# A change to a kernel

A Trainium2 kernel in Tile for eight cores. Each change is traced through the code before it is run; then its result is given, and at the end why.

## The inputs

From the reference program:

~~~python
kernel_name = 'mk_seq_postln_d1_jaxref_r4_c38f5d'
~~~

The reference program's inputs, by name, type and shape, before any split over the cores:

~~~text
L0_attn_q: bfloat16 [8, 1024, 256]
L0_attn_in_proj_weight: bfloat16 [768, 256]
L0_attn_in_proj_bias: bfloat16 [768]
L0_attn_out_w: bfloat16 [256, 256]
L0_attn_out_b: bfloat16 [256]
L0_attn_rel_pe: bfloat16 [129, 16]
L0_ffn_w1: bfloat16 [1024, 256]
L0_ffn_b1: bfloat16 [1024]
L0_ffn_w2: bfloat16 [256, 1024]
L0_ffn_b2: bfloat16 [256]
~~~

## The kernel

This version passes the check below.

~~~python
from concourse import bass, mybir
BF = mybir.dt.bfloat16
F32 = mybir.dt.float32
ACT = mybir.ActivationFunctionType
ALU = mybir.AluOpType
AX = mybir.AxisListType
ET = mybir.EngineType
NCH = 4
EPS = 1e-5
SHIFT = 32.0
LAG = 3
def input_shard_spec():
    return {"L0_attn_q": (("core_a", "core_b", "hbm"), None, None)}
def kernel(tc, ins, outs):
    nc = tc.nc
    out = outs[0]
    x_d = ins["L0_attn_q"]
    from contextlib import ExitStack
    with ExitStack() as ctx:
        cst = ctx.enter_context(tc.tile_pool(name="cst", bufs=1))
        wrk = ctx.enter_context(tc.tile_pool(name="wrk", bufs=2))
        ppool = ctx.enter_context(tc.tile_pool(name="pp", bufs=6))
        ps = ctx.enter_context(tc.tile_pool(name="ps", bufs=3, space=bass.MemoryType.PSUM))
        pso = ctx.enter_context(tc.tile_pool(name="pso", bufs=1, space=bass.MemoryType.PSUM))
        ctx.enter_context(tc.manual_schedule(engines={ET.PE, ET.Activation, ET.DVE, ET.Pool, ET.SP}))
        def S(dt=F32, shape=(128, 2, 512)):
            return ps.tile(list(shape), dt, tag="S", name="S")
        def MI(dt=F32, shape=(128, 512)):
            return pso.tile(list(shape), dt, tag="MI", name="MI")
        xn_t = cst.tile([128, 8, 256], BF, name="xn_t")
        xr = x_d[:, :, :].rearrange("o (t p) e -> p (o t) e", p=128)
        win = cst.tile([128, 6, 256], BF, name="win")
        wr = ins["L0_attn_in_proj_weight"][:, :].rearrange("(t p) e -> p t e", p=128)
        bin_d = ins["L0_attn_in_proj_bias"]
        pe_d = ins["L0_attn_rel_pe"]
        binq = cst.tile([128, 6], BF, name="binq")
        pe2 = cst.tile([2, 8, 16], BF, name="pe2")
        pe_n = cst.tile([128, 16], BF, name="pe_n")
        bv = cst.tile([128, 256], BF, name="bv")
        wo_n = cst.tile([128, 2, 256], BF, name="wo_n")
        w1_n = cst.tile([128, 8, 256], BF, name="w1_n")
        w2_n = cst.tile([128, 2, 1024], BF, name="w2_n")
        b1 = cst.tile([128, 8], BF, name="b1")
        b2 = cst.tile([128, 256], BF, name="b2")
        wo_p = cst.tile([128, 2, 16, 32], BF, name="wo_p")
        nc.scalar.dma_start(out=win[:, 0:3:2, :], in_=wr[:, 0:3:2, :])
        nc.sync.dma_start(out=xn_t[:, 0:4, :], in_=xr[:, 0:4, :])
        nc.sync.dma_start(out=xn_t[:, 4:8, :], in_=xr[:, 4:8, :])
        nc.scalar.dma_start(out=binq[:], in_=bin_d[:].rearrange("(t p) -> p t", p=128), allow_slow_non_contiguous=True)
        for i in range(2):
            nc.scalar.dma_start(out=pe2[i:i + 1, :, :], in_=pe_d[128 * i:128 * i + 1, :].unsqueeze(1).to_broadcast([1, 8, 16]))
        nc.sync.dma_start(out=pe_n[:], in_=pe_d[0:128, :])
        nc.sync.dma_start(out=win[:, 4:6, :], in_=wr[:, 4:6, :])
        nc.sync.dma_start(out=bv[:], in_=bin_d[512:768].partition_broadcast(128))
        nc.sync.dma_start(out=win[:, 1:4:2, :], in_=wr[:, 1:4:2, :])
        zt = cst.tile([128, 512], BF, name="zt")
        nc.vector.memset(zt[:], 0.0)
        ident = cst.tile([128, 128], BF, name="ident")
        nc.gpsimd.memset(ident[:], 0.0)
        nc.gpsimd.affine_select(out=ident[:], in_=ident[:], pattern=[[-1, 128]], compare_op=ALU.not_equal,
                                fill=1.0, base=0, channel_multiplier=1)
        hm = cst.tile([128, 8], F32, name="hm")
        nc.gpsimd.memset(hm[:], 1.0)
        nc.gpsimd.affine_select(out=hm[:], in_=hm[:], pattern=[[-16, 8]], compare_op=ALU.is_ge,
                                fill=0.0, base=0, channel_multiplier=1)
        nc.gpsimd.affine_select(out=hm[:], in_=hm[:], pattern=[[16, 8]], compare_op=ALU.is_ge,
                                fill=0.0, base=15, channel_multiplier=-1)
        vaug = cst.tile([128, 8, 16, 32], BF, name="vaug")
        nc.vector.memset(vaug[:], 0.0)
        nc.vector.memset(vaug[:, :, :, 16:17], 1.0)
        rs = cst.tile([128, 2, 8, 16], BF, name="rs")
        nc.gpsimd.memset(rs[:], 0.0)
        for rg in range(4):
            nc.gpsimd.affine_select(out=rs[:], in_=rs[:], pattern=[[-16, 2], [0, 8], [-1, 16]],
                                    compare_op=ALU.not_equal, fill=1.0, base=-32 * rg, channel_multiplier=1)
        m8 = cst.tile([128, 32, 8], BF, name="m8")
        nc.gpsimd.memset(m8[:], 1.0)
        nc.gpsimd.affine_select(out=m8[:], in_=m8[:], pattern=[[0, 32], [-16, 8]], compare_op=ALU.is_ge,
                                fill=0.0, base=0, channel_multiplier=1)
        nc.gpsimd.affine_select(out=m8[:], in_=m8[:], pattern=[[0, 32], [16, 8]], compare_op=ALU.is_ge,
                                fill=0.0, base=15, channel_multiplier=-1)
        seld = cst.tile([128, 4, 32], BF, name="seld")
        nc.gpsimd.memset(seld[:], 0.0)
        nc.gpsimd.affine_select(out=seld[:], in_=seld[:], pattern=[[-32, 4], [0, 32]], compare_op=ALU.not_equal,
                                fill=1.0, base=-16, channel_multiplier=1)
        halfc = cst.tile([128, 2], F32, name="halfc")
        nc.gpsimd.memset(halfc[:], -0.5)
        nc.gpsimd.memset(wo_p[:], 0.0)
        nc.sync.dma_start(out=wo_n[:], in_=ins["L0_attn_out_w"][:, :].rearrange("(t p) e -> p t e", p=128))
        nc.gpsimd.tensor_copy(out=wo_p[:, :, :, 0:16], in_=wo_n[:].rearrange("p t (h d) -> p t h d", d=16))
        warm = MI()
        for _ in range(8):
            nc.tensor.matmul(warm[:], lhsT=zt[:, 0:128], rhs=zt[:], start=True, stop=True)
        winT = cst.tile([128, 2, 768], BF, name="winT")
        winT4 = winT[:].rearrange("p k (t j) -> p k t j", j=128)
        xT = cst.tile([128, 2, 1024], BF, name="xT")
        qT = [cst.tile([128, 1024], BF, name=f"qT{h}") for h in range(2)]
        kT = [[cst.tile([128, 1024], BF, name=f"kT{h}_{v}") for v in range(3)] for h in range(2)]
        wt = cst.tile([128, 376], BF, name="wt")
        pepad = cst.tile([16, 392], BF, name="pepad")
        kb = cst.tile([128, 2, 3], F32, name="kb")
        qbs, qbds, onorm = {}, {}, {}
        def tr_win(ts, t_, ev):
            for k in range(2):
                for n, t in enumerate(ts):
                    o = (k * 2 + n) * 128
                    nc.tensor.transpose(t_[:, o:o + 128], win[:, t, k * 128:(k + 1) * 128], ident[:])
            d = ts[1] - ts[0]
            ev(out=winT4[:, :, ts[0]:ts[1] + 1:d, :], in_=t_[:, 0:512].rearrange("p (k n j) -> p k n j", k=2, n=2))
        def tr_x(th):
            t_ = S(BF, (128, 2048))
            for k in range(2):
                for n in range(4):
                    o = (k * 4 + n) * 128
                    nc.tensor.transpose(t_[:, o:o + 128], xn_t[:, th * 4 + n, k * 128:(k + 1) * 128], ident[:])
                ev = (nc.vector.tensor_copy, nc.scalar.copy)[k]
                ev(out=xT[:, k, th * 512:(th + 1) * 512], in_=t_[:, k * 512:(k + 1) * 512])
        def proj(t, n, dst):
            for k in range(2):
                nc.tensor.matmul(dst, lhsT=winT[:, k, t * 128:(t + 1) * 128],
                                 rhs=xT[:, k, n * 512:(n + 1) * 512], start=(k == 0), stop=(k == 1))
        def q_evac(h, n, src):
            nc.vector.tensor_scalar(out=qT[h][:, n * 512:(n + 1) * 512], in0=src,
                                    scalar1=binq[:, h:h + 1], scalar2=0.25, op0=ALU.add, op1=ALU.mult)
        def mkqbd(c, h):
            q_ = wrk.tile([128, 8, 256], BF, tag="qbd", name="qbd", bufs=3)
            qbds[(c, h)] = q_
            for g in range(8):
                nc.vector.tensor_scalar(out=q_[:, g, :], in0=qT[h][:, c * 256:(c + 1) * 256], scalar1=hm[:, g:g + 1],
                                        scalar2=None, op0=ALU.mult)
        def mkqb(c, h, rg):
            if rg == 0:
                qbs[(c, h)] = wrk.tile([128, 8, 256], BF, tag="qb", name="qb", bufs=3)
            p_ = MI()
            for pp in range(2):
                nc.tensor.matmul(p_[:, pp * 256:(pp + 1) * 256],
                                 lhsT=rs[32 * rg:32 * rg + 32, pp, :, :].rearrange("p a b -> p (a b)"),
                                 rhs=qT[h][32 * rg:32 * rg + 32, c * 256:(c + 1) * 256], start=True, stop=True)
            m8b = m8[:].rearrange("p a b -> p (a b)").unsqueeze(1).to_broadcast([128, 2, 256])
            nc.vector.tensor_tensor(out=qbs[(c, h)][:, 2 * rg:2 * rg + 2, :], in0=p_[:].rearrange("p (a i) -> p a i", a=2),
                                    in1=m8b, op=ALU.mult)
        t_ = S(BF, (128, 2048))
        tr_win((0, 2), t_, nc.scalar.copy)
        tr_x(0)
        tr_x(1)
        e_ = MI()
        nc.tensor.matmul(e_[:, 0:2], lhsT=pe2[:].rearrange("p h d -> p (h d)"), rhs=ident[0:2, 0:2], start=True, stop=True)
        edge = cst.tile([128, 2], F32, name="edge")
        nc.vector.tensor_copy(out=edge[:], in_=e_[:, 0:2])
        for h in range(2):
            nc.vector.tensor_copy(out=kb[:, h, 0:1], in_=binq[:, 2 + h:3 + h])
            for v in range(2):
                nc.vector.tensor_tensor(out=kb[:, h, 1 + v:2 + v], in0=binq[:, 2 + h:3 + h], in1=edge[:, v:v + 1], op=ALU.add)
        q_ = MI()
        proj(0, 0, q_[:])
        q_evac(0, 0, q_[:])
        k_ = S()
        for n in range(2):
            proj(2, n, k_[:, n, :])
        mkqbd(0, 0)
        nc.scalar.activation(out=kT[0][2][:, 512:1024], in_=k_[:, 1, :], func=ACT.Identity, bias=kb[:, 0, 2:3], scale=1.0)
        nc.scalar.activation(out=kT[0][2][:, 0:512], in_=k_[:, 0, :], func=ACT.Identity, bias=kb[:, 0, 2:3], scale=1.0)
        t_ = S(BF, (128, 2048))
        tr_win((4, 5), t_, nc.vector.tensor_copy)
        nc.scalar.activation(out=kT[0][0][:], in_=k_[:].rearrange("p a b -> p (a b)"), func=ACT.Identity, bias=kb[:, 0, 0:1], scale=1.0)
        woT = cst.tile([128, 4, 256], BF, name="woT")
        w1T = cst.tile([128, 2, 1024], BF, name="w1T")
        w2T = cst.tile([128, 8, 256], BF, name="w2T")
        al1 = cst.tile([128, 8], F32, name="al1")
        al2 = cst.tile([128, 2], F32, name="al2")
        b1f = cst.tile([128, 8], F32, name="b1f")
        sg1 = cst.tile([128, 8, 256], BF, name="sg1")
        sg2 = cst.tile([128, 2, 1024], BF, name="sg2")
        def mkv(tp):
            p_ = MI()
            for b in range(2):
                for k in range(2):
                    nc.tensor.matmul(p_[:, b * 256:(b + 1) * 256], lhsT=xT[:, k, (2 * tp + b) * 128:(2 * tp + b + 1) * 128],
                                     rhs=winT[:, k, 512:768], start=(k == 0), stop=(k == 1))
            for b in range(2):
                nc.vector.tensor_tensor(out=vaug[:, 2 * tp + b, :, 0:16],
                                        in0=p_[:, b * 256:(b + 1) * 256].rearrange("p (h d) -> p h d", d=16),
                                        in1=bv[:].rearrange("p (h d) -> p h d", d=16), op=ALU.add)
        def mkwt():
            t_ = MI(BF, (128, 1024))
            nc.tensor.transpose(t_[0:16, 0:128], pe_n[:], ident[:])
            nc.vector.tensor_copy(out=pepad[:, 128:256], in_=t_[0:16, 0:128])
            nc.vector.tensor_copy(out=pepad[:, 0:128], in_=edge[0:16, 0:1].to_broadcast([16, 128]))
            nc.vector.tensor_copy(out=pepad[:, 256:392], in_=edge[0:16, 1:2].to_broadcast([16, 136]))
            for r in range(8):
                nc.sync.dma_start(out=wt[16 * r:16 * r + 16, :], in_=pepad[:, 8 - r:8 - r + 376])
            late_loads()
        def late_loads():
            nc.sync.dma_start(out=wo_p[:, :, 0, 16:17], in_=ins["L0_attn_out_b"][:].rearrange("(t p o) -> p t o", p=128, o=1),
                              allow_slow_non_contiguous=True)
            nc.sync.dma_start(out=w1_n[:], in_=ins["L0_ffn_w1"][:, :].rearrange("(t p) e -> p t e", p=128))
            nc.sync.dma_start(out=w2_n[:], in_=ins["L0_ffn_w2"][:, :].rearrange("(t p) e -> p t e", p=128))
            nc.sync.dma_start(out=b1[:], in_=ins["L0_ffn_b1"][:].rearrange("(t p) -> p t", p=128), allow_slow_non_contiguous=True)
            nc.sync.dma_start(out=b2[:], in_=ins["L0_ffn_b2"][:].partition_broadcast(128))
        def mktrw(ts):
            t_ = MI(BF, (128, 1024))
            tr_win(ts, t_, nc.vector.tensor_copy)
        def mkq(h, n):
            q_ = MI()
            proj(h, n, q_[:])
            q_evac(h, n, q_[:])
        def mkk1(n):
            k_ = MI()
            proj(3, n, k_[:])
            sl = slice(n * 512, (n + 1) * 512)
            nc.vector.tensor_scalar(out=kT[1][0][:, sl], in0=k_[:], scalar1=kb[:, 1, 0:1], scalar2=None, op0=ALU.add)
            for v in (2, 1):
                nc.vector.tensor_scalar(out=kT[1][v][:, sl], in0=kT[1][0][:, sl], scalar1=edge[:, v - 1:v], scalar2=None, op0=ALU.add)
        def mkk0lo():
            nc.vector.tensor_scalar(out=kT[0][1][:], in0=kT[0][0][:], scalar1=edge[:, 0:1], scalar2=None, op0=ALU.add)
        def sign_of(dst, src):
            f = "p a b -> p (a b)"
            nc.vector.tensor_scalar(out=dst[:].rearrange(f), in0=src[:].rearrange(f), scalar1=3e38, scalar2=1.0, op0=ALU.mult, op1=ALU.min)
            nc.vector.tensor_scalar(out=dst[:].rearrange(f), in0=dst[:].rearrange(f), scalar1=-1.0, scalar2=None, op0=ALU.max)
        def prep_al1():
            nc.vector.tensor_reduce(out=al1[:], in_=w1_n[:], axis=AX.X, op=ALU.add, apply_absolute_value=True)
            nc.vector.tensor_scalar(out=al1[:], in0=al1[:], scalar1=1.0 / 256, scalar2=None, op0=ALU.mult)
            nc.vector.tensor_copy(out=b1f[:], in_=b1[:])
        def prep_al2():
            nc.vector.tensor_reduce(out=al2[:], in_=w2_n[:], axis=AX.X, op=ALU.add, apply_absolute_value=True)
            nc.vector.tensor_scalar(out=al2[:], in0=al2[:], scalar1=1.0 / 1024, scalar2=None, op0=ALU.mult)
        def scale_sg2():
            for t in range(2):
                nc.vector.tensor_scalar(out=sg2[:, t, :], in0=sg2[:, t, :], scalar1=al2[:, t:t + 1], scalar2=None, op0=ALU.mult)
        def mkwoT():
            t_ = MI(BF, (128, 1024))
            for q in range(4):
                for t in range(2):
                    nc.tensor.transpose(t_[:, (q * 2 + t) * 128:(q * 2 + t + 1) * 128],
                                        wo_p[:, t, 4 * q:4 * q + 4, :].rearrange("p a b -> p (a b)"), ident[:])
            nc.vector.tensor_copy(out=woT[:].rearrange("p q e -> p (q e)"), in_=t_[:])
        def mkw1T(k):
            t_ = MI(BF, (128, 1024))
            for m in range(8):
                nc.tensor.transpose(t_[:, m * 128:(m + 1) * 128], sg1[:, m, k * 128:(k + 1) * 128], ident[:])
            nc.vector.tensor_copy(out=w1T[:, k, :], in_=t_[:])
        def mkw2T(mh):
            t_ = MI(BF, (128, 1024))
            for m in range(4):
                for t in range(2):
                    nc.tensor.transpose(t_[:, (m * 2 + t) * 128:(m * 2 + t + 1) * 128],
                                        sg2[:, t, (mh * 4 + m) * 128:(mh * 4 + m + 1) * 128], ident[:])
            nc.vector.tensor_copy(out=w2T[:, mh * 4:mh * 4 + 4, :].rearrange("p m d -> p (m d)"), in_=t_[:])
        def far_units(c, hf, jb, v, w0, w):
            def mk(t):
                def score():
                    s_ = S()
                    for b in range(2):
                        rg = 2 * t + b
                        nc.tensor.matmul(s_[:, b, 0:2 * w], lhsT=kT[hf][v][32 * rg:32 * rg + 32, jb * 128:(jb + 1) * 128],
                                         rhs=qbds[(c, hf)][32 * rg:32 * rg + 32, 2 * rg:2 * rg + 2, w0:w0 + w], start=True, stop=True)
                    p_ = ppool.tile([128, 2, 512], BF, tag="P", name="P")
                    nc.scalar.activation(out=p_[:, :, 0:2 * w], in_=s_[:, :, 0:2 * w], func=ACT.Exp, bias=-SHIFT)
                    segs = [(2 * (2 * t + b) + pp, p_[:, b, pp * w:(pp + 1) * w]) for b in range(2) for pp in range(2)]
                    return [(jb, w0, w, segs)]
                return score
            return [mk(0), mk(1)]
        def near_unit(c, hf, subs):
            def score():
                s_ = S()
                n = len(subs)
                for b, (jb, s, v) in enumerate(subs):
                    nc.tensor.matmul(s_[:, b, :], lhsT=kT[hf][v][:, jb * 128:(jb + 1) * 128],
                                     rhs=qbds[(c, hf)][:, :, s * 64:s * 64 + 64], start=True, stop=(v != 0))
                    if v == 0:
                        sv = s_[:, b, :].rearrange("p (h i) -> p h i", i=64)
                        for g in range(8):
                            o = jb * 128 - (c * 256 + s * 64 + 8 * g) + 184
                            nc.tensor.matmul(sv[:, :, 8 * g:8 * g + 8], lhsT=wt[:, o:o + 128],
                                             rhs=qbs[(c, hf)][:, :, s * 64 + 8 * g:s * 64 + 8 * g + 8], start=False, stop=(g == 7))
                p_ = ppool.tile([128, 2, 512], BF, tag="P", name="P")
                nc.scalar.activation(out=p_[:, 0:n, :], in_=s_[:, 0:n, :], func=ACT.Exp, bias=-SHIFT)
                return [(jb, s * 64, 64, [(h, p_[:, b, h * 64:(h + 1) * 64]) for h in range(8)]) for b, (jb, s, v) in enumerate(subs)]
            return score
        def plan(c, hf):
            near, far = [], []
            for jb in range(7, -1, -1):
                if jb == 2 * c - 1:
                    near.append((jb, 0, 0))
                    far += far_units(c, hf, jb, 1, 64, 192)
                elif jb == 2 * c:
                    near += [(jb, 0, 0), (jb, 1, 0), (jb, 2, 0), (jb, 3, 1)]
                elif jb == 2 * c + 1:
                    near += [(jb, 0, 2), (jb, 1, 0), (jb, 2, 0), (jb, 3, 0)]
                elif jb == 2 * c + 2:
                    near.append((jb, 3, 0))
                    far += far_units(c, hf, jb, 2, 0, 192)
                else:
                    far += far_units(c, hf, jb, 1 if jb < 2 * c else 2, 0, 256)
            ns = [near_unit(c, hf, near[i:i + 2]) for i in range(0, len(near), 2)]
            if c == 0:
                return far[:10] + [u for p in zip(far[10:], ns) for u in p] + ns[len(far) - 10:]
            res = []
            while far or ns:
                res += far[:2] + ns[:1]
                far, ns = far[2:], ns[1:]
            return res
        class Acc:
            pass
        def av(acc, entry):
            for jb, w0, w, segs in entry:
                if acc.o is None:
                    acc.o = pso.tile([128, 2, 256], F32, tag="O", name="O")
                for h, ap in segs:
                    cg, qd = h % 4, h // 4
                    nc.tensor.matmul(acc.o[32 * cg:32 * cg + 32, qd, w0:w0 + w], lhsT=vaug[:, jb, acc.hf * 8 + h, :], rhs=ap,
                                     start=cg not in acc.started, stop=False, skip_group_check=True)
                    acc.started.add(cg)
        def osb_copy(acc):
            acc.osb = wrk.tile([128, 512], BF, tag="osb", name="osb")
            nc.vector.tensor_copy(out=acc.osb[:], in_=acc.o[:].rearrange("p a b -> p (a b)"))
        def normalise(acc):
            d_ = MI()
            nc.tensor.matmul(d_[:], lhsT=seld[:].rearrange("p a b -> p (a b)"), rhs=acc.osb[:], start=True, stop=True)
            rec = wrk.tile([128, 512], F32, tag="rec", name="rec")
            nc.vector.reciprocal(out=rec[:], in_=d_[:])
            on = wrk.tile([128, 2, 256], BF, tag=f"on{acc.hf}", name=f"on{acc.hf}")
            nc.vector.tensor_tensor(out=on[:].rearrange("p a b -> p (a b)"), in0=acc.osb[:], in1=rec[:], op=ALU.mult)
            onorm[(acc.c, acc.hf)] = on
        hpre = [cst.tile([128, 8, 256], BF, name=f"hpre{c}") for c in range(NCH)]
        xb = [cst.tile([128, 2, 256], F32, name=f"xb{c}") for c in range(NCH)]
        fin = [cst.tile([128, 2, 256], BF, name=f"fin{c}") for c in range(NCH)]
        def layernorm(src, dst):
            st = wrk.tile([128, 2, 6], F32, tag="st", name="st")
            mv = wrk.tile([128, 2, 2], F32, tag="mv", name="mv")
            for t in range(2):
                nc.vector.bn_stats(out=st[:, t, :], in_=src[:, t, :])
            for t in range(2):
                nc.vector.bn_aggr(out=mv[:, t, :], in_=st[:, t, :])
            ve = wrk.tile([128, 2], F32, tag="ve", name="ve")
            rstd = wrk.tile([128, 2], F32, tag="rstd", name="rstd")
            nc.gpsimd.tensor_scalar(out=ve[:], in0=mv[:, :, 1], scalar1=EPS, scalar2=None, op0=ALU.add)
            nc.gpsimd.tensor_tensor(out=rstd[:], in0=ve[:], in1=halfc[:], op=ALU.pow)
            for t in range(2):
                nc.vector.tensor_scalar(out=dst[:, t, :], in0=src[:, t, :], scalar1=mv[:, t, 0:1], scalar2=rstd[:, t:t + 1],
                                        op0=ALU.subtract, op1=ALU.mult)
        xns, xnTs = {}, {}
        def post_y(c):
            y_ = MI()
            yv = y_[:].rearrange("p (t e) -> p t e", t=2)
            for t in range(2):
                for q in range(4):
                    nc.tensor.matmul(yv[:, t, :], lhsT=onorm[(c, q // 2)][:, q % 2, t * 128:(t + 1) * 128], rhs=woT[:, q, :],
                                     start=(q == 0), stop=(q == 3))
            r_ = wrk.tile([128, 2, 256], F32, tag="r", name="r")
            nc.vector.tensor_tensor(out=r_[:], in0=yv, in1=xn_t[:, 2 * c:2 * c + 2, :], op=ALU.add)
            xn = wrk.tile([128, 2, 256], BF, tag="xn", name="xn")
            layernorm(r_, xn)
            for t in range(2):
                nc.gpsimd.tensor_tensor(out=xb[c][:, t, :], in0=xn[:, t, :], in1=b2[:], op=ALU.add)
            xns[c] = xn
        def post_t(c):
            t_ = MI(BF, (128, 1024))
            for k in range(2):
                for t in range(2):
                    o = (k * 2 + t) * 128
                    nc.tensor.transpose(t_[:, o:o + 128], xns[c][:, t, k * 128:(k + 1) * 128], ident[:])
            xnT = wrk.tile([128, 2, 256], BF, tag="xnT", name="xnT")
            nc.vector.tensor_copy(out=xnT[:].rearrange("p a b -> p (a b)"), in_=t_[:, 0:512])
            xnTs[c] = xnT
        def ffn1(c, m, dst):
            for k in range(2):
                nc.tensor.matmul(dst, lhsT=w1T[:, k, m * 128:(m + 1) * 128], rhs=xnTs[c][:, k, :], start=(k == 0), stop=(k == 1))
        def post_f(c, mp):
            f_ = MI()
            for u in range(2):
                ffn1(c, 2 * mp + u, f_[:, u * 256:(u + 1) * 256])
            for u in range(2):
                m = 2 * mp + u
                nc.vector.tensor_scalar(out=hpre[c][:, m, :], in0=f_[:, u * 256:(u + 1) * 256], scalar1=al1[:, m:m + 1],
                                        scalar2=b1f[:, m:m + 1], op0=ALU.mult, op1=ALU.add)
        def gelu(c):
            nc.scalar.activation(out=hpre[c][:].rearrange("p a b -> p (a b)"), in_=hpre[c][:].rearrange("p a b -> p (a b)"), func=ACT.Gelu)
        ysave = {}
        def ffn2(c, t):
            if t == 0:
                ysave[c] = MI() if c < 2 else S(F32, (128, 512))
            yv = ysave[c][:].rearrange("p (t e) -> p t e", t=2)
            for m in range(8):
                nc.tensor.matmul(yv[:, t, :], lhsT=hpre[c][:, m, t * 128:(t + 1) * 128], rhs=w2T[:, m, :], start=(m == 0), stop=(m == 7))
        def ln2(c):
            yv = ysave[c][:].rearrange("p (t e) -> p t e", t=2)
            r_ = wrk.tile([128, 2, 256], F32, tag="r", name="r")
            nc.vector.tensor_tensor(out=r_[:], in0=yv, in1=xb[c][:], op=ALU.add)
            layernorm(r_, fin[c])
        every = [cst.tile([128, 8, 512], BF, name=f"every{c % 2}_{c}") if c < 2 else None for c in range(NCH)]
        every[2], every[3] = (cst.tile([128, 8, 512], BF, name=f"every{c}") for c in (2, 3))
        cc = ctx.enter_context(tc.collective(replica_groups=[list(range(8))], shared_outs=[e[:] for e in every], sems=NCH))
        def send(c):
            cc.remote_dma_broadcast_einops(every[c][:], fin[c][:].rearrange("p a b -> p (a b)"), remote_sem=cc.sems[c], repeat="R p f -> S p R f")
        def store(c):
            cc.wait_inc(cc.sems[c], 16, acquire=[every[c][:]])
            for t in range(2):
                tok = c * 256 + t * 128
                nc.sync.dma_start(out=out[:, tok:tok + 128, :].rearrange("r p e -> p r e"),
                                  in_=every[c][:].rearrange("p r (t e) -> p r t e", t=2)[:, :, t, :])
        blocks = [(c, hf) for c in range(NCH) for hf in range(2)]
        tasks = {}
        def at(b, s, *fs):
            tasks.setdefault((b, s), []).extend(fs)
        def L(f, *a):
            return lambda: f(*a)
        at(0, 0, L(mkv, 3)); at(0, 1, mkwt); at(0, 2, L(mktrw, (1, 3)), mkk0lo); at(0, 3, L(mkv, 2))
        at(0, 4, L(mkqb, 0, 0, 0)); at(0, 5, L(mkk1, 0)); at(0, 6, L(mkv, 1)); at(0, 7, L(mkqb, 0, 0, 1))
        at(0, 8, L(mkqb, 0, 0, 2)); at(0, 9, L(mkqb, 0, 0, 3)); at(0, 10, L(mkv, 0)); at(0, 11, L(mkk1, 1))
        at(0, 12, L(mkq, 1, 0), L(mkqbd, 0, 1)); at(0, 13, L(mkq, 0, 1)); at(0, 14, L(mkq, 1, 1))
        for rg, s in enumerate((3, 5, 6, 7)):
            at(1, s, L(mkqb, 0, 1, rg))
        at(1, 8, mkwoT); at(1, 9, prep_al1); at(1, 11, L(sign_of, sg1, w1_n))
        for rg, s in enumerate((12, 13, 14, 15)):
            at(1, s, L(mkqb, 1, 0, rg))
        at(1, 10, L(mkqbd, 1, 0))
        at(2, 7, L(mkw1T, 0)); at(2, 8, L(mkw1T, 1))
        at(3, 11, prep_al2); at(3, 13, L(sign_of, sg2, w2_n)); at(3, 15, scale_sg2)
        at(4, 2, L(mkw2T, 0)); at(4, 3, L(mkw2T, 1))
        for b, (c, hf) in enumerate(blocks):
            if 2 <= b and b + 1 < len(blocks):
                c2, h2 = blocks[b + 1]
                sl = (3, 5, 9, 11) if hf == 0 else (5, 6, 7, 8)
                if b == 4:
                    sl = (5, 7, 9, 11)
                for rg, s in enumerate(sl):
                    at(b, s, L(mkqb, c2, h2, rg))
                at(b, 9, L(mkqbd, c2, h2))
            if hf == 0 and c > 0:
                at(b, 6, L(post_y, c - 1)); at(b, 10, L(post_t, c - 1))
                for mp in range(4):
                    at(b, 12 + mp, L(post_f, c - 1, mp))
        at(5, 1, L(gelu, 0), L(gelu, 1))
        at(5, 9, L(ffn2, 0, 0)); at(5, 10, L(ffn2, 0, 1), L(ln2, 0), L(send, 0))
        at(5, 12, L(ffn2, 1, 0)); at(5, 13, L(ffn2, 1, 1), L(ln2, 1), L(send, 1))
        at(7, 5, L(store, 0)); at(7, 9, L(store, 1))
        stream = []
        for b, (c, hf) in enumerate(blocks):
            acc = Acc()
            acc.c, acc.hf, acc.o, acc.started = c, hf, None, set()
            us = plan(c, hf)
            for j, u in enumerate(us):
                stream.append((b, j, u, acc, j == len(us) - 1))
            assert len(us) == 17, len(us)
        pend = []
        ready = []
        for b, j, u, acc, last in stream:
            entry = u()
            for f in ready:
                f()
            ready = []
            if (b, j) in tasks and not (b > 0 and False):
                for f in tasks.pop((b, j)):
                    f()
            if b > 0 and j == 4:
                normalise(prev)
            pend.append((entry, acc, last))
            if len(pend) > LAG:
                e, a, l = pend.pop(0)
                av(a, e)
                if l:
                    osb_copy(a)
                    prev = a
        assert not tasks, tasks
        for e, a, l in pend:
            av(a, e)
        gelu(2)
        osb_copy(a)
        normalise(a)
        post_y(3)
        ffn2(2, 0)
        ffn2(2, 1)
        post_t(3)
        f2 = [S(F32, (128, 4, 256)) for _ in range(2)]
        for m in range(8):
            ffn1(3, m, f2[m // 4][:, m % 4, :])
            nc.scalar.activation(out=hpre[3][:, m, :], in_=f2[m // 4][:, m % 4, :], func=ACT.Gelu, bias=b1f[:, m:m + 1], scale=al1[:, m:m + 1])
        ln2(2)
        send(2)
        ffn2(3, 0)
        ffn2(3, 1)
        ln2(3)
        send(3)
        store(2)
        store(3)
~~~

## The check

Each version is built for the chip and then run in the instruction-level simulator with its race detector on. The run must end, and the outputs must be finite and agree with the reference within bounds. A version can fail by a data race, a semaphore race, a deadlock, NaN or inf, wrong values, a read of memory that it has not written, or a refusal by the build. The simulator fills memory that was never written with NaN and refuses most reads of bytes that still belong to an earlier tile. Tile gives a tile its slot at its first write; tiles of one tag take their slots in the order in which the code first writes them, while other ready work may be reordered; a deadlock over slots is found when the kernel is built. The race detector takes semaphore waits and drains, with what follows from them, as order. Queue order serves between TensorE's matmuls and transposes, except in the row-tile case below; on another engine it does not order a compute instruction's write after an earlier compute instruction's read, whatever the distance. It also counts as data races, when nothing orders them, two engines on one PSUM bank and 32-partition quadrant, reads included; two matmuls from different row tiles of one tiling mode into one bank and quadrant; and two Pool instructions in which different Q7 cores both read or both write the same 16 partitions, the cores being counted from each operand's start partition. A wait on an engine's compute instruction covers its earlier compute instructions. Most reads of SBUF or PSUM bytes last written under another tensor's name are refused, padding included.

## Change 1, to the kernel above

~~~diff
--- before.py
+++ after.py
@@ -68,20 +68,15 @@
         vaug = cst.tile([128, 8, 16, 32], BF, name="vaug")
         nc.vector.memset(vaug[:], 0.0)
         nc.vector.memset(vaug[:, :, :, 16:17], 1.0)
-        rs = cst.tile([128, 2, 8, 16], BF, name="rs")
-        nc.gpsimd.memset(rs[:], 0.0)
-        for rg in range(4):
-            nc.gpsimd.affine_select(out=rs[:], in_=rs[:], pattern=[[-16, 2], [0, 8], [-1, 16]],
-                                    compare_op=ALU.not_equal, fill=1.0, base=-32 * rg, channel_multiplier=1)
         m8 = cst.tile([128, 32, 8], BF, name="m8")
         nc.gpsimd.memset(m8[:], 1.0)
         nc.gpsimd.affine_select(out=m8[:], in_=m8[:], pattern=[[0, 32], [-16, 8]], compare_op=ALU.is_ge,
                                 fill=0.0, base=0, channel_multiplier=1)
         nc.gpsimd.affine_select(out=m8[:], in_=m8[:], pattern=[[0, 32], [16, 8]], compare_op=ALU.is_ge,
                                 fill=0.0, base=15, channel_multiplier=-1)
-        seld = cst.tile([128, 4, 32], BF, name="seld")
-        nc.gpsimd.memset(seld[:], 0.0)
-        nc.gpsimd.affine_select(out=seld[:], in_=seld[:], pattern=[[-32, 4], [0, 32]], compare_op=ALU.not_equal,
+        sel4 = cst.tile([128, 4], BF, name="sel4")
+        nc.gpsimd.memset(sel4[:], 0.0)
+        nc.gpsimd.affine_select(out=sel4[:], in_=sel4[:], pattern=[[-32, 4]], compare_op=ALU.not_equal,
                                 fill=1.0, base=-16, channel_multiplier=1)
         halfc = cst.tile([128, 2], F32, name="halfc")
         nc.gpsimd.memset(halfc[:], -0.5)
@@ -128,17 +123,15 @@
             for g in range(8):
                 nc.vector.tensor_scalar(out=q_[:, g, :], in0=qT[h][:, c * 256:(c + 1) * 256], scalar1=hm[:, g:g + 1],
                                         scalar2=None, op0=ALU.mult)
-        def mkqb(c, h, rg):
-            if rg == 0:
-                qbs[(c, h)] = wrk.tile([128, 8, 256], BF, tag="qb", name="qb", bufs=3)
-            p_ = MI()
-            for pp in range(2):
-                nc.tensor.matmul(p_[:, pp * 256:(pp + 1) * 256],
-                                 lhsT=rs[32 * rg:32 * rg + 32, pp, :, :].rearrange("p a b -> p (a b)"),
-                                 rhs=qT[h][32 * rg:32 * rg + 32, c * 256:(c + 1) * 256], start=True, stop=True)
-            m8b = m8[:].rearrange("p a b -> p (a b)").unsqueeze(1).to_broadcast([128, 2, 256])
-            nc.vector.tensor_tensor(out=qbs[(c, h)][:, 2 * rg:2 * rg + 2, :], in0=p_[:].rearrange("p (a i) -> p a i", a=2),
-                                    in1=m8b, op=ALU.mult)
+        def qb_load(c, h):
+            qb = qbs[(c, h)] = wrk.tile([128, 8, 256], BF, tag="qb", name="qb", bufs=3)
+            for r in range(8):
+                nc.sync.dma_start(out=qb[16 * r:16 * r + 16, :, :],
+                                  in_=qT[h][:, c * 256:(c + 1) * 256].rearrange("(h d) i -> d h i", d=16))
+        def qb_mask(c, h, part):
+            m8b = m8[:].rearrange("p a b -> p (a b)").unsqueeze(1).to_broadcast([128, 4, 256])
+            sl = qbs[(c, h)][:, 4 * part:4 * part + 4, :]
+            nc.vector.tensor_tensor(out=sl, in0=sl, in1=m8b, op=ALU.mult)
         t_ = S(BF, (128, 2048))
         tr_win((0, 2), t_, nc.scalar.copy)
         tr_x(0)
@@ -314,13 +307,24 @@
         def osb_copy(acc):
             acc.osb = wrk.tile([128, 512], BF, tag="osb", name="osb")
             nc.vector.tensor_copy(out=acc.osb[:], in_=acc.o[:].rearrange("p a b -> p (a b)"))
-        def normalise(acc):
+        def norm_den(acc):
             d_ = MI()
-            nc.tensor.matmul(d_[:], lhsT=seld[:].rearrange("p a b -> p (a b)"), rhs=acc.osb[:], start=True, stop=True)
-            rec = wrk.tile([128, 512], F32, tag="rec", name="rec")
-            nc.vector.reciprocal(out=rec[:], in_=d_[:])
+            for k in range(4):
+                nc.tensor.matmul(d_[:, 4 * k:4 * k + 4], lhsT=acc.osb[:, k * 128:(k + 1) * 128], rhs=sel4[:], start=True, stop=True)
+            rec = wrk.tile([128, 16], F32, tag="rec", name="rec")
+            nc.vector.reciprocal(out=rec[:], in_=d_[:, 0:16])
+            acc.rhl = rhl = wrk.tile([128, 2, 16], BF, tag="rhl", name="rhl")
+            nc.vector.tensor_copy(out=rhl[:, 0, :], in_=rec[:])
+            nc.vector.tensor_tensor(out=rhl[:, 1, :], in0=rec[:], in1=rhl[:, 0, :], op=ALU.subtract)
+        def norm_mul(acc):
+            d_ = MI()
+            for k in range(4):
+                for z in range(2):
+                    nc.tensor.matmul(d_[:, k * 128:(k + 1) * 128],
+                                     lhsT=acc.rhl[:, z, 4 * k:4 * k + 4].unsqueeze(2).to_broadcast([128, 4, 32]),
+                                     rhs=ident[:], start=(z == 0), stop=(z == 1))
             on = wrk.tile([128, 2, 256], BF, tag=f"on{acc.hf}", name=f"on{acc.hf}")
-            nc.vector.tensor_tensor(out=on[:].rearrange("p a b -> p (a b)"), in0=acc.osb[:], in1=rec[:], op=ALU.mult)
+            nc.vector.tensor_tensor(out=on[:].rearrange("p a b -> p (a b)"), in0=acc.osb[:], in1=d_[:], op=ALU.mult)
             onorm[(acc.c, acc.hf)] = on
         hpre = [cst.tile([128, 8, 256], BF, name=f"hpre{c}") for c in range(NCH)]
         xb = [cst.tile([128, 2, 256], F32, name=f"xb{c}") for c in range(NCH)]
@@ -405,35 +409,29 @@
             tasks.setdefault((b, s), []).extend(fs)
         def L(f, *a):
             return lambda: f(*a)
-        at(0, 0, L(mkv, 3)); at(0, 1, mkwt); at(0, 2, L(mktrw, (1, 3)), mkk0lo); at(0, 3, L(mkv, 2))
-        at(0, 4, L(mkqb, 0, 0, 0)); at(0, 5, L(mkk1, 0)); at(0, 6, L(mkv, 1)); at(0, 7, L(mkqb, 0, 0, 1))
-        at(0, 8, L(mkqb, 0, 0, 2)); at(0, 9, L(mkqb, 0, 0, 3)); at(0, 10, L(mkv, 0)); at(0, 11, L(mkk1, 1))
-        at(0, 12, L(mkq, 1, 0), L(mkqbd, 0, 1)); at(0, 13, L(mkq, 0, 1)); at(0, 14, L(mkq, 1, 1))
-        for rg, s in enumerate((3, 5, 6, 7)):
-            at(1, s, L(mkqb, 0, 1, rg))
-        at(1, 8, mkwoT); at(1, 9, prep_al1); at(1, 11, L(sign_of, sg1, w1_n))
-        for rg, s in enumerate((12, 13, 14, 15)):
-            at(1, s, L(mkqb, 1, 0, rg))
-        at(1, 10, L(mkqbd, 1, 0))
-        at(2, 7, L(mkw1T, 0)); at(2, 8, L(mkw1T, 1))
+        at(0, 0, L(mkv, 3), L(qb_load, 0, 0)); at(0, 1, mkwt); at(0, 3, L(mkv, 2), mkk0lo)
+        at(0, 4, L(mktrw, (1, 3))); at(0, 6, L(mkv, 1)); at(0, 7, L(mkk1, 0)); at(0, 8, L(mkk1, 1), L(qb_mask, 0, 0, 0))
+        at(0, 9, L(mkv, 0), L(qb_mask, 0, 0, 1)); at(0, 10, L(mkq, 1, 0), L(qb_load, 0, 1)); at(0, 13, L(mkqbd, 0, 1))
+        at(0, 12, L(mkq, 0, 1), L(qb_load, 1, 0)); at(0, 15, L(mkq, 1, 1))
+        at(1, 8, mkwoT); at(1, 10, prep_al1); at(1, 13, L(sign_of, sg1, w1_n))
+        at(1, 6, L(qb_mask, 0, 1, 0)); at(1, 7, L(qb_mask, 0, 1, 1))
+        at(2, 8, L(mkw1T, 0)); at(2, 10, L(mkw1T, 1))
         at(3, 11, prep_al2); at(3, 13, L(sign_of, sg2, w2_n)); at(3, 15, scale_sg2)
-        at(4, 2, L(mkw2T, 0)); at(4, 3, L(mkw2T, 1))
+        at(5, 2, L(mkw2T, 0)); at(5, 3, L(mkw2T, 1))
         for b, (c, hf) in enumerate(blocks):
-            if 2 <= b and b + 1 < len(blocks):
+            if 1 <= b and b + 1 < len(blocks):
                 c2, h2 = blocks[b + 1]
-                sl = (3, 5, 9, 11) if hf == 0 else (5, 6, 7, 8)
-                if b == 4:
-                    sl = (5, 7, 9, 11)
-                for rg, s in enumerate(sl):
-                    at(b, s, L(mkqb, c2, h2, rg))
-                at(b, 9, L(mkqbd, c2, h2))
+                if b > 1:
+                    at(b, 0, L(qb_load, c2, h2))
+                at(b, 13, L(qb_mask, c2, h2, 0)); at(b, 14, L(qb_mask, c2, h2, 1))
+                at(b, 12, L(mkqbd, c2, h2))
             if hf == 0 and c > 0:
-                at(b, 6, L(post_y, c - 1)); at(b, 10, L(post_t, c - 1))
+                at(b, 7, L(post_y, c - 1)); at(b, 11, L(post_t, c - 1))
                 for mp in range(4):
-                    at(b, 12 + mp, L(post_f, c - 1, mp))
+                    at(b, 13 + mp, L(post_f, c - 1, mp))
         at(5, 1, L(gelu, 0), L(gelu, 1))
         at(5, 9, L(ffn2, 0, 0)); at(5, 10, L(ffn2, 0, 1), L(ln2, 0), L(send, 0))
-        at(5, 12, L(ffn2, 1, 0)); at(5, 13, L(ffn2, 1, 1), L(ln2, 1), L(send, 1))
+        at(5, 13, L(ffn2, 1, 0)); at(5, 14, L(ffn2, 1, 1), L(ln2, 1), L(send, 1))
         at(7, 5, L(store, 0)); at(7, 9, L(store, 1))
         stream = []
         for b, (c, hf) in enumerate(blocks):
@@ -450,11 +448,13 @@
             for f in ready:
                 f()
             ready = []
-            if (b, j) in tasks and not (b > 0 and False):
+            if (b, j) in tasks:
                 for f in tasks.pop((b, j)):
                     f()
             if b > 0 and j == 4:
-                normalise(prev)
+                norm_den(prev)
+            if b > 0 and j == 5:
+                norm_mul(prev)
             pend.append((entry, acc, last))
             if len(pend) > LAG:
                 e, a, l = pend.pop(0)
@@ -467,7 +467,8 @@
             av(a, e)
         gelu(2)
         osb_copy(a)
-        normalise(a)
+        norm_den(a)
+        norm_mul(a)
         post_y(3)
         ffn2(2, 0)
         ffn2(2, 1)
~~~

### Trace

1. The hunks in order.
- `rs` (bf16, [128,2,8,16]) and its Pool selects go. `seld` [128,4,32] becomes `sel4` [128,4].
- `mkqb` (PE replication through MI, DVE mask) becomes `qb_load` (eight SP DMAs from `qT[h]` into tag "qb", bufs=3) and `qb_mask` (DVE in place, two halves of four heads).
- `normalise` splits into `norm_den` (four matmuls into 16 MI columns, reciprocal, hi/lo pair `rhl`) and `norm_mul` (eight matmuls into MI, then the product).
- The `at(...)` slots are rewritten.
- The main loop calls `norm_den` at j=4 and `norm_mul` at j=5; the tail calls both.

2. `sel4`. The predicate is p - 16 - 32a, filled with 1.0 where it is zero, so column a selects row 32a+16. That is the ones column of `vaug` (`vaug[:, :, :, 16:17]`) for group cg=a. All 128 rows are written by the memset first. Closed.

3. `norm_den`. For k=0, `lhsT=acc.osb[:, 0:128]` against `sel4` gives `d_[token, cg]`, 128 by 4. The last trip, k=3, fills columns 12..15. Each matmul is one complete group with start=True, and a later start clears bits in the bank, not data. `nc.vector.reciprocal` reads columns 0:16, all written. Rows 17..31 of each group in `osb` are zero because `vaug` was zeroed, so no NaN enters. Closed.

4. `rhl` and `norm_mul`. hi is bf16(rec) and lo is rec - hi, so the pair keeps about 16 bits. The stationary operand is `[128,4,32]` with a zero last step: 128 columns, partitions from dim 0. Against `ident` it gives `d_[32cg+j, token] = hi + lo`. Does start=True of k=1 damage the sum of k=0? No: both z trips of k=0 come before it, and the Trainium skill's PSUM page says that `first_mm` clears bits and leaves data. The product takes `osb` from SBUF and `d_` from PSUM, one PSUM input, which that page allows. Columns (qd, i) match k*128+token. Closed.

5. MI has one slot. Is an MI tile held across another MI request? `norm_den`'s `d_` ends at the reciprocal, before `norm_mul` asks. `ysave[0]` lives from (5,9) to `ln2` at (5,10), and `ysave[1]` from (5,13) to (5,14). Block 5 also has `mkw2T` at 2 and 3, norms at 4 and 5, `mkqbd` at 12 and `qb_mask` at 13 and 14. None requests MI inside those spans. No cycle.

6. The schedule. With LAG=3 the last unit of a block is popped at j=2 of the next, so `prev` is set before j=4. `post_y` at 7 follows `norm_mul` at 5. `post_f` uses slots 13..16, and 17 units exist, so `tasks` empties. `mkw1T` at (2,8) and (2,10) precedes `post_f` at (2,13), and `sg1` is made at (1,13). `mkw2T` at (5,2) follows `scale_sg2` at (3,15) and precedes `ffn2` at (5,9).
In block 0, `plan` gives 12 far and 5 near units; the first near unit is j=11, and both halves of `qb_mask(0,0)` are issued at 8 and 9. `mkv(0)` at 9 precedes its first use, the j=11 entry popped at j=14. `mktrw` at 4 precedes `mkk1` at 7 and `mkq(1,0)` at 10. Closed.

7. "qb" slots. Loads come in the order (0,0), (0,1), (1,0), then (1,1) at (2,0). The fourth needs the slot of (0,0), whose last reader is a near unit of block 0. Each mask precedes its block: (1,0) at (1,13) and (1,14), and (3,1) at (6,13) and (6,14). Tile orders the DMA before the mask and the mask before the matmuls. Closed.

8. Sources of `qb_load`. At (0,0), `qT[0]` columns 0:256 were written by `q_evac(0, 0, ...)`. (0,1) at slot 10 follows `mkq(1,0)` in the same list. (1,0) reads columns 256:512 from the same first evacuation. (2,0) and later need `mkq(0,1)` or `mkq(1,1)`, at 12 and 15 of block 0. By name and column the producers come first.

9. Addressing of that source. Intended: `qb[16r+d, h, i] = qT[16h+d, i]`, which agrees with the removed replication and with `m8`. The lines are `in_=qT[h][:, c * 256:(c + 1) * 256].rearrange("(h d) i -> d h i", d=16)`, `qT` being [128, 1024] bf16 in SBUF. Dim 0 is d: step one row, count 16. Dim 1 is h: step 16 rows, count 8. Dim 2 is i: step 1, count 256.
So is a non-leading dimension stepping whole partitions? Yes, by 16. The Trainium skill's DMA page gives this very form, an SBUF tensor viewed as `(k p) f -> p k f`: the DGE takes the partition from dim 0 alone and applies later steps inside that partition's row. It adds that such a DMA builds and runs. Its exemption is a destination walked through a shape register; this is a source with fixed shape.

10. Numbers under that rule. A row is 1024 elements, 2048 bytes. One h step is 16*1024 = 16384 elements, 32768 bytes along the partition. For h=0 the read is right: partitions 0..15, columns 0:256. For h=1 it starts 32 KiB further in the same partition, far past the 2 KiB row of `qT[0]`, in another tile or in unwritten space. For h=7 it starts 7*32768 = 229376 bytes further, exactly 224 KiB, so from any base at or above 0 it lies beyond a trn2 partition's active SBUF. All eight r trips use this source, as does every later load.

11. Could another reading rescue it? If the simulator walked the pattern flat over the tensor, 16 rows would mean 16 partitions and the values would be exact; no printed line shows which reading it takes. The other operands avoid the problem: `wt` loads read `pepad[:, 8 - r:8 - r + 376]`, whose partition step is only in dim 0, and the destination `qb[16 * r:16 * r + 16, :, :]` is likewise plain. A builder refusal is possible too, but the page says this form builds.

12. Weighing. The normalisation, the slots, MI and the masks close. The remaining fault is the source pattern of `qb_load`, first met at (0,0), on every schedule, before any output. With the chip's addressing it reads bytes of other tiles and runs past the partition, which the check refuses before wrong values can reach an output. A refusal at build ranks next. A pass rests on flat addressing of the pattern, which stays a substantial possibility since everything else is consistent with it. The forecast is an illegal read.

Verdict before the run: it reads memory that it has not written, or goes out of bounds (chance of passing: 40 in 100).

### Result

The version was refused by the build.

~~~text
AssertionError: matmul: the stationary operand (lhsT) lowers to [[32, 128], [1, 4], [0, 32]], which must be a [K, M] pattern with exactly one free dimension (got 3 dims including the partition dim); slice or rearrange lhsT so its free dims merge (the compiler back end: "RHS AP can only have one free dimension")
~~~

## Trying a fix

The message names a stationary operand `[[32, 128], [1, 4], [0, 32]]`. That is `acc.rhl[:, z, 4 * k:4 * k + 4].unsqueeze(2).to_broadcast([128, 4, 32])` in `norm_mul`: `rhl` has 2*16 = 32 elements per partition, four columns step by 1, and each is repeated 32 times with step 0. Steps 1 and 0 cannot merge into the one free dimension that `lhsT` may have. Change 1 added this line; step 4 of the trace closed it by counting 128 columns and left the number of dimensions aside. A repair can supply the repeated reciprocals as 128 adjacent elements. `norm_den` is the place, since it writes both halves once per block and VectorE inputs may be broadcast. The other printed `lhsT` operands are single runs or merge into one.

~~~diff
--- before.py
+++ after.py
@@ -314,7 +314,8 @@
             rec = wrk.tile([128, 16], F32, tag="rec", name="rec")
             nc.vector.reciprocal(out=rec[:], in_=d_[:, 0:16])
-            acc.rhl = rhl = wrk.tile([128, 2, 16], BF, tag="rhl", name="rhl")
-            nc.vector.tensor_copy(out=rhl[:, 0, :], in_=rec[:])
-            nc.vector.tensor_tensor(out=rhl[:, 1, :], in0=rec[:], in1=rhl[:, 0, :], op=ALU.subtract)
+            acc.rhl = rhl = wrk.tile([128, 2, 16, 32], BF, tag="rhl", name="rhl")
+            recb = rec[:].unsqueeze(2).to_broadcast([128, 16, 32])
+            nc.vector.tensor_copy(out=rhl[:, 0, :, :], in_=recb)
+            nc.vector.tensor_tensor(out=rhl[:, 1, :, :], in0=recb, in1=rhl[:, 0, :, :], op=ALU.subtract)
         def norm_mul(acc):
             d_ = MI()
@@ -322,5 +323,5 @@
                 for z in range(2):
                     nc.tensor.matmul(d_[:, k * 128:(k + 1) * 128],
-                                     lhsT=acc.rhl[:, z, 4 * k:4 * k + 4].unsqueeze(2).to_broadcast([128, 4, 32]),
+                                     lhsT=acc.rhl[:, z, 4 * k:4 * k + 4, :].rearrange("p a b -> p (a b)"),
                                      rhs=ident[:], start=(z == 0), stop=(z == 1))
             on = wrk.tile([128, 2, 256], BF, tag=f"on{acc.hf}", name=f"on{acc.hf}")
~~~

The operand becomes 128 adjacent bf16 elements, one free dimension, with the same values. `rhl` grows to 2048 bytes in each of two slots, which the smaller `rec` offsets: it fell from 2048 to 64 bytes per slot. MI use and order stay. The open risk is the source of `qb_load`, whose h dimension steps 16 partitions: the build stopped before showing how the check reads it. Flat addressing lets the version pass; the chip's addressing would refuse it. Chance of passing: 68 in 100.

The patched version was refused by the build.

~~~text
ValueError: I-288: the build refuses the DMA traced at kernel.py:129. Dim 1 of its source access pattern on qT0_172, [[1024, 16], [16384, 8], [1, 256]] ([step, count] in elements), steps 16 partitions, but only dim 0's step may select partitions of SB. Step partitions in dim 0 only: reorder the other side of the copy instead, or issue one DMA for each step of dim 1.
~~~

### A second try, on top of the first

The first fault is gone: the matmul operand is no longer named, and a second fault that it hid now shows, the one that steps 9 and 10 of the trace found. The message names the source on `qT0_172`, `[[1024, 16], [16384, 8], [1, 256]]`. A row of `qT[h]` is 1024 elements, so the h step of `"(h d) i -> d h i"` is 16*1024 = 16384 elements, or 16 partitions, in dim 1. Change 1 added that line in `qb_load`. A repair has to step partitions in dim 0 only. Head g of the half lies on rows 16g to 16g+15, so one DMA per g fills `qb[0:16, g, :]`. Doubling the filled rows three times, from 16 to 128, gives all eight copies with 8+3 = 11 DMAs, where the message's literal split would take 8*8 = 64. The other printed DMAs step SBUF partitions in dim 0 only.

~~~diff
--- before.py
+++ after.py
@@ -126,7 +126,8 @@
         def qb_load(c, h):
             qb = qbs[(c, h)] = wrk.tile([128, 8, 256], BF, tag="qb", name="qb", bufs=3)
-            for r in range(8):
-                nc.sync.dma_start(out=qb[16 * r:16 * r + 16, :, :],
-                                  in_=qT[h][:, c * 256:(c + 1) * 256].rearrange("(h d) i -> d h i", d=16))
+            for g in range(8):
+                nc.sync.dma_start(out=qb[0:16, g, :], in_=qT[h][16 * g:16 * g + 16, c * 256:(c + 1) * 256])
+            for n in (16, 32, 64):
+                nc.sync.dma_start(out=qb[n:2 * n, :, :], in_=qb[0:n, :, :])
         def qb_mask(c, h, part):
             m8b = m8[:].rearrange("p a b -> p (a b)").unsqueeze(1).to_broadcast([128, 4, 256])
~~~

Every source and destination now steps partitions in dim 0 alone, and `qb[16r+d, g, i]` holds `qT[h][16g+d, i]` as `m8` expects. The doubling copies read rows that earlier DMAs wrote, on disjoint partitions of one tile, and Tile makes each wait for those writes. SBUF and PSUM use stay as they were. The new risk is more DMAs waiting in the SP queue, none on a later SP instruction; a further hidden fault is the larger one. Chance of passing: 82 in 100.

The patched version passed the check.

The last run confirms that the patched version passes the check; it was not run on a chip. The two patches together cure both faults and keep the change's design. The first patch had already removed the operand's message. In the second, each doubling waits for the rows before it, where eight copies independent of each other stood; 64 direct DMAs would avoid that chain. The first try's "the chip's addressing would refuse it" is false: addressing refuses nothing; the build refused the pattern.

## Why change 1 failed

Two free dimensions with counts above 1 merge only if the outer step equals the inner step times the inner count; a zero step inside a nonzero one then gives 0 and stays apart. That a stationary operand may have one free dimension comes from the message. Before the change `seld` and `rs` were flattened.

The second rule is that dim 0 alone selects SBUF partitions. Before the change a matmul with `rs` did the replication, and no DMA read `qT[h]`.

On a chip. The build refuses this version, so no program exists and nothing reaches a chip.

The trace in hindsight. Step 4 went wrong. It met the deciding operand, "`[128,4,32]` with a zero last step: 128 columns, partitions from dim 0", and checked only the partition dimension and the column count. It assumed that two free dimensions are acceptable for a stationary operand.

Steps 9 and 10 hold, and the second run bears out step 9's rule. Step 12's forecast of an illegal read is false of this check: the build refuses the source before any read, the outcome that step 12 ranked next and that step 11 thought unlikely. Step 11's flat reading, on which a pass was to rest, is excluded too. Step 12's "The normalisation ... close" is false. So are its "The remaining fault is the source pattern of `qb_load`" and its "everything else is consistent with it": the stationary operand of `norm_mul` was a second fault, and it stops the build whichever way the DMA source is addressed. Step 7's "Each mask precedes its block" is false of (0,0) and (0,1): their masks are issued inside their own blocks, at (0,8) and (0,9) and at (1,6) and (1,7). This does no harm, because the first near unit of both blocks is j=11.

To carry over. When a change broadcasts a slice into a matmul's `lhsT`, write its steps and counts and check that the free dimensions merge into one; a zero step inside a nonzero one never does when both counts are above 1. Do the same for the SBUF side of a DMA, and check that only dim 0 steps partitions, apart from the exempt destination that step 9 names.
